# A change to a kernel

A Trainium2 kernel in raw Bass for eight cores. Each change is traced through the code before it is run; then its result is given, and at the end why.

## The inputs

From the reference program:

~~~python
kernel_name = 'mk_metaformer_d1_conv_nhwc384_1a5eb8'
_drawn_inputs = setup_inputs
def setup_inputs(seed: int = 0):
    np.random.seed(seed)
    _w = jnp.asarray
    def _rec_inputs():
        import jax
        import jax.numpy as jnp
        _gk = jax.random.key(seed)
        x = -0.0005963 + 1.001 * jax.random.normal(jax.random.fold_in(_gk, 1), (8, 32, 32, 384), jnp.float32)
        return x
    x = _rec_inputs()
    def _L0_conv_setup():
        import jax, jax.numpy as jnp
        import numpy as np
        B, H, W, DIM = (8, 32, 32, 384)
        HEAD_DIM = 32
        NUM_HEADS = DIM // HEAD_DIM
        ATTN_DIM = NUM_HEADS * HEAD_DIM
        GP_NUM = 20
        key = jax.random.key(seed)
        k1, k2, k3, k4 = jax.random.split(key, 4)
        x = jax.random.normal(k1, (B, H, W, DIM), dtype=jnp.float32)
        W_qkv = jax.random.normal(k2, (DIM, 3 * ATTN_DIM), dtype=jnp.float32) * DIM ** (-0.5)
        gp_w = jax.random.normal(k3, (GP_NUM, DIM), dtype=jnp.float32) * DIM ** (-0.5)
        t_param = jnp.ones((1,), dtype=jnp.float32)
        W_proj = jax.random.normal(k4, (ATTN_DIM, DIM), dtype=jnp.float32) * ATTN_DIM ** (-0.5)
        return {'x': x, 'W_qkv': W_qkv, 'gp_w': gp_w, 't_param': t_param, 'W_proj': W_proj}
    _L0_conv_all = _L0_conv_setup()
    _L0_conv_in = {k: v for k, v in _L0_conv_all.items() if k in ('W_qkv', 'gp_w', 't_param', 'W_proj', )}
    del _L0_conv_all
    def _L0_ffn_setup():
        import jax, jax.numpy as jnp
        import numpy as np
        D_MODEL = 384
        D_FF = 1536
        key = jax.random.key(seed)
        k_x, k1, k2, k3, k4 = jax.random.split(key, 5)
        std = 0.02
        return {'x': jax.random.normal(k_x, (16, 2048, D_MODEL), dtype=jnp.float32), 'c_fc_1': std * jax.random.normal(k1, (1536, 32), dtype=jnp.float32), 'c_fc_2': std * jax.random.normal(k2, (1, 12), dtype=jnp.float32), 'c_proj_1': std * jax.random.normal(k3, (32, 1536), dtype=jnp.float32), 'c_proj_2': std * jax.random.normal(k4, (12, 1), dtype=jnp.float32)}
    _L0_ffn_all = _L0_ffn_setup()
    _L0_ffn_in = {k: v for k, v in _L0_ffn_all.items() if k in ('c_fc_1', 'c_fc_2', 'c_proj_1', 'c_proj_2', )}
    del _L0_ffn_all
    return {
        "x": x,
        "L0_conv_W_qkv": _L0_conv_in["W_qkv"],
        "L0_conv_gp_w": _L0_conv_in["gp_w"],
        "L0_conv_t_param": _L0_conv_in["t_param"],
        "L0_conv_W_proj": _L0_conv_in["W_proj"],
        "L0_ffn_c_fc_1": _L0_ffn_in["c_fc_1"],
        "L0_ffn_c_fc_2": _L0_ffn_in["c_fc_2"],
        "L0_ffn_c_proj_1": _L0_ffn_in["c_proj_1"],
        "L0_ffn_c_proj_2": _L0_ffn_in["c_proj_2"],
    }
def setup_inputs(seed=0):
    import zlib
    import numpy as np
    out = dict(_drawn_inputs(seed))
    spreads = {}
    factors = {'L0_conv_gp_w': 8.0,
     'L0_ffn_c_fc_1': 8.0,
     'L0_ffn_c_fc_2': 8.0,
     'L0_ffn_c_proj_1': 8.0,
     'L0_ffn_c_proj_2': 8.0}
    for name, (base, spread) in spreads.items():
        noise = np.random.default_rng([zlib.crc32(name.encode()), seed]).standard_normal(out[name].shape)
        drawn = base * np.exp(spread * noise) if base else spread * noise
        out[name] = jnp.asarray(drawn.astype(out[name].dtype))
    for name, factor in factors.items():
        out[name] = (out[name] * factor).astype(out[name].dtype)
    return out
~~~

## The kernel

This version passes the check below. Parts that the changes do not touch are left out, as marked.

~~~python
from contextlib import ExitStack
import concourse.bass as bass
from concourse import mybir
F32 = mybir.dt.float32
F32R = mybir.dt.float32r
ALU = mybir.AluOpType
ACT = mybir.ActivationFunctionType
X = mybir.AxisListType.X
P = 128
CORES = 8
TOK, DIM = 1024, 384
HEAD_DIM, GP_NUM, FF = 32, 20, 1536
HEADS = DIM // HEAD_DIM
HG = P // HEAD_DIM
GROUPS = HEADS // HG
KC = DIM // P
TT = TOK // P
CH = 512
NC = TOK // CH
KRON = 32
KIN = DIM // KRON
FB = FF // P
# ... lines 23 to 37 left out
CHUNKS = TT // CHUNK
CW = CHUNK * P
TILE_BANKS = (0, 2)
Z_BANK, H_BANKS, P_BANK = 4, (1, 5, 6, 7), 3
PAIRS, HIDDEN = FB // 2, 12
WIDE = DIM + KRON
BY_HAND = 2
DRAIN = TILES - LAG
# ... lines 46 to 52 stand in the diff
def qk0_bank(what, half):
    return 6 * half + (what == "k")
def xt_bank(t):
    return t if t < 6 else t - 4
def over(first, steps, pieces=6):
    return tuple(first + i * steps // pieces for i in range(pieces))
def every_other(first, steps, pieces=6):
    return tuple(first + 2 * (i * steps // pieces) for i in range(pieces))
# ... lines 61 to 77 left out
W_PART_STEPS, FC1_AT = 7, 9
# ... lines 79 to 112 left out
def splits_at(step):
    return [(what, g, piece) for what in "qkg" for g in range(GROUPS) for piece in range(PIECES)
            if (g > 0 or what == "g") and split_step(what, g, piece) == step]
def metaformer_layer(nc, x, w_qkv, w_proj, w_proj_last, gp_blocks, t_param, fc1, fc2, p1, p2_blocks, p2, out):
    x_t = x.rearrange("(t p) c -> t p c", p=P)
    out_t = out.rearrange("(t p) c -> t p c", p=P)
    with ExitStack() as ctx:
        def sb(name, shape, dt=F32):
            return ctx.enter_context(nc.sbuf_tensor(name, shape, dt))
        def sem(name):
            return ctx.enter_context(nc.semaphore(name))
        wqkv = sb("wqkv", [P, GROUPS, 3, KC, P])
        wproj = sb("wproj", [P, KC, WIDE])
        gpb = sb("gpb", [P, GROUPS, HG * GP_NUM])
        fc1_s = sb("fc1_s", [P, FF], F32R)
        w_last = sb("w_last", [P, WIDE])
        f2_s = sb("f2_s", [P, KIN])
        p1_s = sb("p1_s", [P, FB, KRON])
        p2_s, p2_row = sb("p2_s", [P, DIM]), sb("p2_row", [P, KIN])
        f2_sum, f2_mean = sb("f2_sum", [P, 1]), sb("f2_mean", [P, 1])
        w_sum, w_mean = sb("w_sum", [P, KC]), sb("w_mean", [P, KC])
# ... lines 134 to 140 left out
        attn_t = sb("attn_t", [P, GROUPS, TOK])
# ... lines 142 to 159 left out
        neg_s = sb("neg_s", [P, COPIES, TOK])
        neg_max, row_sum = sb("neg_max", [P, TILES]), sb("row_sum", [P, TILES])
        log_sum, neg_lse = sb("log_sum", [P, TILES]), sb("neg_lse", [P, TILES])
        lse_hi, lse_lo = sb("lse_hi", [TT, P], F32R), sb("lse_lo", [TT, P], F32R)
        attn = sb("attn", [P, RING, TOK])
        csum, crec = sb("csum", [P, TILES]), sb("crec", [P, TILES])
        vc = sb("vc", [P, VALUES, HEAD_DIM])
# ... lines 167 to 173 stand in the diff
        w_rows = w_work[:, 0:KC * DIM].rearrange("p (a i) -> p a i", i=KIN)
        w_halves = w_work[:, KC * DIM:KC * DIM + 6 * KC * KRON].rearrange("p (a i) -> p a i", i=6)
        w_thirds = w_work[:, KC * DIM + 6 * KC * KRON:KC * DIM + 9 * KC * KRON].rearrange("p (a i) -> p a i", i=3)
        w_pair = w_work[:, KC * DIM + 9 * KC * KRON:KC * DIM + 10 * KC * KRON]
        z4 = g_hi[:, :].rearrange("p (t r j) -> p t r j", r=P // KRON, j=KRON)
        g_work = attn_t[:, GROUPS - 1, :]
        g_halves = g_work[:, 0:10 * NT].rearrange("p (a m) -> p a m", a=NT)
# ... lines 181 to 183 left out
        x_work = wqkv[:, 0, :, :, :].rearrange("p w k n -> p (w k n)")
        x_blocks = x_work[:, 0:DIM].rearrange("p (j i) -> p j i", i=KIN)
        x_halves = x_work[:, DIM:DIM + 6 * KRON].rearrange("p (j i) -> p j i", i=6)
        x_thirds = x_work[:, DIM + 6 * KRON:DIM + 9 * KRON].rearrange("p (j i) -> p j i", i=3)
        x_pair = x_work[:, DIM + 9 * KRON:DIM + 10 * KRON]
        part_s = q_src[:, 0:2 * WIDE].rearrange("p (i c) -> p i c", c=WIDE)
        mlp_part = o_s
        spread = kg_src[:, 0:2 * DIM].rearrange("p (i j k) -> p i j k", i=2, k=KIN)
        ps = ctx.enter_context(nc.psum_tensor("ps", [P, 8, CH], F32))
# ... lines 193 to 199 stand in the diff
            sem("last_in"), sem("centred_ok"), sem("x_part_ok"), sem("x_part_step"))
        first_in, wproj_in, w_part_step, wide_ok = sem("first_in"), sem("wproj_in"), sem("w_part_step"), sem("wide_ok")
        ident_ok, const_ok, ones_ok = sem("ident_ok"), sem("const_ok"), sem("ones_ok")
        t_neg, t_exp, t_act, t_dve, fc1_ok = sem("t_neg"), sem("t_exp"), sem("t_act"), sem("t_dve"), sem("fc1_ok")
        x_stat, x_var_ok, x_rstd_ok, xn_ok, xt_mm, xt_ok = (
            sem("x_stat"), sem("x_var_ok"), sem("x_rstd_ok"), sem("xn_ok"), sem("xt_mm"), sem("xt_ok"))
        qk0_mm, qk0_hi, qk0_lo, q0_whole = sem("qk0_mm"), sem("qk0_hi"), sem("qk0_lo"), sem("q0_whole")
        logit0_mm, logit0_ok = sem("logit0_mm"), sem("logit0_ok")
        side_mm, side_free, alt_free = sem("side_mm"), sem("side_free"), sem("alt_free")
        split_hi, q_split, k_split, g_split = sem("split_hi"), sem("q_split"), sem("k_split"), sem("g_split")
        stacked = [sem(f"stacked{h}") for h in range(HG)]
        g_stacked = [sem(f"g_stacked{h}") for h in range(G_SLOTS)]
        g_exp, g_add, g_sum, g_rec, g_ok = sem("g_exp"), sem("g_add"), sem("g_sum"), sem("g_rec"), sem("g_ok")
        s_mm, s_max, s_exp, s_log, lse_ok, lse_hi_ok = (
            sem("s_mm"), sem("s_max"), sem("s_exp"), sem("s_log"), sem("lse_ok"), sem("lse_hi_ok"))
        lse_in = [sem(f"lse_in{h}") for h in range(HG)]
        st_mm, st_exp, gg_mm, a_ok = sem("st_mm"), sem("st_exp"), sem("gg_mm"), sem("a_ok")
        c_ok, vc_ok, av_mm, av_ev = sem("c_ok"), sem("vc_ok"), sem("av_mm"), sem("av_ev")
        attn_in = [sem("attn_in0"), sem("attn_in1")]
        part_ok = sem("part_ok")
        pj_mm, y_ok, y_stat, y_var_ok, y_rstd_ok = (
            sem("pj_mm"), sem("y_ok"), sem("y_stat"), sem("y_var_ok"), sem("y_rstd_ok"))
        z_hi_ok, z4_ok, z_mm, z_ok = sem("z_hi_ok"), sem("z4_ok"), sem("z_mm"), sem("z_ok")
        h_mm, h_ok, p_mm, p_ev, e_mm = sem("h_mm"), sem("h_ok"), sem("p_mm"), sem("p_ev"), sem("e_mm")
        out_ok, spread_ok, fold_ok, last_vc_ok = sem("out_ok"), sem("spread_ok"), sem("fold_ok"), sem("last_vc_ok")
        stored = sem("stored")
        dve_step, pool_step = sem("dve_step"), sem("pool_step")
# ... lines 227 to 233 left out
        def stacked_by(hd):
            g, h = divmod(hd, HG)
            return 6 * 16 * (g + 1) - (3 * 16 if h == 0 else 0)
        def turns_at(s):
            return [item[:3] for item in SIDE if item[3][-1] + 1 == s]
        block = ctx.enter_context(nc.Block())
        @block.sync
# ... lines 241 to 255 stand in the diff
                                 parts[r][rows, :].bitcast(F32)).then_inc(signal, 16)
            def rows_of(hd):
                return slice(HEAD_DIM * (hd % HG), HEAD_DIM * (hd % HG + 1))
            def stack_q(hd, places=range(3)):
                stack((q_hi, q_hi, q_lo), q_st, rows_of(hd), hd % HG, stacked[hd % HG], places)
            def stack_k(hd, places=range(3)):
                stack((k_hi, k_lo, k_hi), k_st, rows_of(hd), hd % HG, stacked[hd % HG], places)
            def restack_q(hd):
                sp.wait_ge(q_split, hd // HG)
                sp.wait_ge(st_mm, TT * (hd - HG + 1))
                stack_q(hd)
            def restack_k(hd):
                sp.wait_ge(k_split, hd // HG)
                stack_k(hd)
            def stack_g(hd):
                sp.wait_ge(g_split, hd // HG + 1)
                if hd >= G_SLOTS:
                    sp.wait_ge(gg_mm, TT * (hd - G_SLOTS + 1))
                stack((g_hi, g_hi, g_lo), ga_st, rows_of(hd), hd % G_SLOTS, g_stacked[hd % G_SLOTS])
                stack((g_hi, g_lo, g_hi), gb_st, rows_of(hd), hd % G_SLOTS, g_stacked[hd % G_SLOTS])
            def load_lse(hd):
                for r, part in enumerate((lse_hi, lse_lo)):
                    if r == 0:
                        sp.wait_ge(lse_hi_ok, hd + 1)
                    else:
                        wait_taken(sp, "lse", hd, 0)
# ... lines 282 to 287 stand in the diff
                                 o_s[HEAD_DIM * c:HEAD_DIM * (c + 1), hd % 2, :]).then_inc(last_attn[c] if hd == HEADS - 1 else attn_in[hd % 2], 16)
            def load_last(_):
                sp.wait_ge(wide_ok, 1)
                for c in range(AV_PARTS):
                    sp.dma_start(w_last[HEAD_DIM * c:HEAD_DIM * (c + 1), DIM:WIDE],
                                 wproj[P - HEAD_DIM:P, KC - 1, DIM:WIDE]).then_inc(last_in, 16)
            def stack_first_q(half, signal):
                cols = slice(half * CH, (half + 1) * CH)
                sp.wait_ge(qk0_hi, qk0_count("q", half))
                for r, part in enumerate((q_hi, q_hi, q_lo)):
                    if part is q_lo:
                        sp.wait_ge(qk0_lo, qk0_count("q", half))
                    sp.dma_start(q_st[HEAD_DIM * r:HEAD_DIM * (r + 1), 0, cols].bitcast(F32),
                                 part[rows_of(0), cols].bitcast(F32)).then_inc(signal, 16)
            def stack_both(hd):
                stack_q(hd)
                stack_k(hd)
            stack_first_q(0, first_in)
            sp.wait_ge(qk0_hi, qk0_count("k", 1))
# ... lines 307 to 315 stand in the diff
                sp.dma_start(dst, src).then_inc(weights_in, 16)
            jobs = []
            for hd in range(HEADS):
                g = hd // HG
                if g > 0:
                    passed = TT * (hd - HG) + TT + LAG
                    jobs.append((max(split_step("q", g, PIECES - 1) + 1, passed), restack_q, hd))
                    jobs.append((max(split_step("k", g, PIECES - 1) + 1, passed + 0.1), restack_k, hd))
# ... lines 324 to 328 left out
            jobs.append((LAG + 0.2, stack_both, HG - 1))
            for _, job, hd in sorted(jobs, key=lambda j: j[0]):
                job(hd)
            def store(a, b):
                sp.dma_start(out_t[a:b].rearrange("t p c -> p t c"), y[:, a:b, 0:DIM]).then_inc(stored, 16)
            for c in range(CHUNKS - 1):
                sp.wait_ge(out_ok, CHUNK * (c + 1))
                store(CHUNK * c, CHUNK * (c + 1))
            for t in range(TT - CHUNK, TT):
                sp.wait_ge(out_ok, t + 1)
                store(t, t + 1)
            sp.wait_ge(stored, 16 * (CHUNKS - 1 + CHUNK))
        @block.gpsimd
        def _(pool):
# ... lines 343 to 351 left out
            pool.tensor_tensor(fold_half[:, :, :], ident[:, 0:2 * KRON].rearrange("p (r j) -> p r j", r=2),
                               ident[:, 2 * KRON:P].rearrange("p (r j) -> p r j", r=2), ALU.add).then_inc(fold_ok, 1)
            pool.wait_ge(fold_ok, 1)
            pool.tensor_tensor(fold[:, :], fold_half[:, 0, :], fold_half[:, 1, :], ALU.add).then_inc(fold_ok, 1)
            pool.memset(gw[:, :, :], 0.0).then_inc(const_ok, 1)
            pool.memset(ones[:, :], 1.0).then_inc(const_ok, 1)
            for t in range(TT):
                pool.wait_ge(x_stat, t + 1)
                pool.tensor_tensor(x_var[:, t:t + 1], x_stats_s[:, t, 7:8], eps1[:, :], ALU.add).then_inc(x_var_ok, 1)
# ... lines 361 to 372 stand in the diff
                cols = slice(piece * PIECE, (piece + 1) * PIECE)
                pool.tensor_copy(hi[:, cols], whole[:, cols]).then_inc(split_hi, 1)
                splits[0] += 1
                pool.wait_ge(split_hi, splits[0])
                last = pool.tensor_tensor(lo[:, cols], whole[:, cols], hi[:, cols].bitcast(F32), ALU.subtract)
                if piece == PIECES - 1:
                    last.then_inc(done, 1)
# ... lines 380 to 395 left out
            def w_part(n):
                if n == 0:
                    pool.wait_ge(wproj_in, 16 * 2)
                    pool.wait_ge(xt_mm, TT)
                    pool.tensor_tensor(w_blocks, wproj[:, :, 0:DIM].rearrange("p k (j i) -> p k j i", i=KIN),
                                       f2_s[:, :].unsqueeze(1).unsqueeze(1).broadcast_to([P, KC, KRON, KIN]),
                                       ALU.mult).then_inc(w_part_step, 1)
                    return
                pool.wait_ge(w_part_step, n)
                m = wproj[:, :, DIM:WIDE]
                if n == 1:
                    pool.tensor_tensor(w_halves, w_rows[:, :, 0:6], w_rows[:, :, 6:12], ALU.add).then_inc(w_part_step, 1)
                elif n == 2:
                    pool.tensor_tensor(w_thirds, w_halves[:, :, 0:3], w_halves[:, :, 3:6], ALU.add).then_inc(w_part_step, 1)
                elif n == 3:
                    pool.tensor_tensor(w_pair, w_thirds[:, :, 0], w_thirds[:, :, 1], ALU.add).then_inc(w_part_step, 1)
                elif n == 4:
                    pool.tensor_tensor(m, w_pair.rearrange("p (k j) -> p k j", k=KC),
                                       w_thirds[:, :, 2].rearrange("p (k j) -> p k j", k=KC), ALU.add).then_inc(w_part_step, 1)
                elif n == 5:
                    pool.wait_ge(centred_ok, 3)
                    pool.tensor_tensor(w_mean[:, :], w_sum[:, :], f2_mean[:, :].broadcast_to([P, KC]),
                                       ALU.mult).then_inc(w_part_step, 1)
# ... lines 419 to 421 left out
            def weigh_g(g, these):
                n = these.stop - these.start
                pool.tensor_tensor(gw[:, these, 0:GP_NUM], gw[:, these, 0:GP_NUM],
                                   grec[:, these].unsqueeze(2).broadcast_to([P, n, GP_NUM]), ALU.mult).then_inc(g_ok, 1)
            def x_part(t, n):
                if t == 0 and n == 0:
                    wait_taken(pool, "v", 0, 1)
                    pool.wait_ge(centred_ok, 2)
# ... lines 430 to 432 left out
                if n == 0:
                    if t > 0:
                        pool.wait_ge(x_part_ok, t)
                    pool.tensor_tensor(x_blocks, y[:, t, 0:DIM].rearrange("p (j i) -> p j i", i=KIN),
                                       f2_s[:, :].unsqueeze(1).broadcast_to([P, KRON, KIN]), ALU.mult).then_inc(x_part_step, 1)
                elif n == 1:
                    pool.tensor_tensor(x_halves, x_blocks[:, :, 0:6], x_blocks[:, :, 6:12], ALU.add).then_inc(x_part_step, 1)
                elif n == 2:
                    pool.tensor_tensor(x_thirds, x_halves[:, :, 0:3], x_halves[:, :, 3:6], ALU.add).then_inc(x_part_step, 1)
                elif n == 3:
                    pool.tensor_tensor(x_pair, x_thirds[:, :, 0], x_thirds[:, :, 1], ALU.add).then_inc(x_part_step, 1)
                elif n == 4:
                    pool.tensor_tensor(z, x_pair, x_thirds[:, :, 2], ALU.add).then_inc(x_part_step, 1)
                elif n == 5:
                    pool.tensor_tensor(mean_part[:, t:t + 1], x_stats_s[:, t, 6:7], f2_sum[:, :],
                                       ALU.mult).then_inc(x_part_step, 1)
# ... lines 449 to 452 left out
            for s in range(STEPS):
                if s % TT == 0 and 0 < s <= TILES:
# ... lines 455 to 457 left out
                    pool.tensor_tensor(neg_lse[:, cols], neg_max[:, cols], log_sum[:, cols],
                                       ALU.subtract).then_inc(lse_ok, 1)
                j = s - LAG
                if 0 <= j < TILES - 1:
# ... lines 462 to 467 left out
                            wait_taken(pool, "v", g, part)
                    if j >= VALUES:
                        pool.wait_ge(av_mm, j - VALUES + 1)
                    pool.wait_ge(c_ok, j + 1)
                    first = m * P + h * HEAD_DIM
                    pool.tensor_tensor(vc[:, j % VALUES, :], v_s[:, g % 2, first:first + HEAD_DIM],
                                       crec[:, j:j + 1].broadcast_to([P, HEAD_DIM]), ALU.mult).then_inc(vc_ok, 1)
# ... lines 475 to 485 stand in the diff
                    g, w = GW_ADD.index(s), gw[:, :, 0:GP_NUM]
                    adds = ((g_halves, w[:, :, 0:10], w[:, :, 10:20]), (g_fifths, g_halves[:, :, 0:5], g_halves[:, :, 5:10]),
                            (g_pairs, g_fifths[:, :, 0:2], g_fifths[:, :, 2:4]), (g_four, g_pairs[:, :, 0], g_pairs[:, :, 1]))
                    pool.wait_ge(g_exp, g + 2)
                    for n, (total, a, b) in enumerate(adds):
                        if n > 0:
                            pool.wait_ge(g_add, len(adds) * (g - 1) + n)
                        pool.tensor_tensor(total, a, b, ALU.add).then_inc(g_add, 1)
                    pool.wait_ge(g_add, len(adds) * g)
                    pool.tensor_tensor(gsum[:, :], g_four, g_fifths[:, :, 4], ALU.add).then_inc(g_sum, 1)
# ... lines 496 to 501 left out
                for what, g, t in turns_at(s):
                    if what == "proj":
                        wait_taken(pool, what, g, t)
                        pool.wait_ge(x_part_ok, t + 1)
                        if g == GROUPS - 1:
                            pool.wait_ge(part_ok, shares().index((0, t)) + 1)
                        pool.tensor_tensor(y[:, t, :], y[:, t, :], part_s[:, shares().index((g, t)) % 2, :],
                                           ALU.add).then_inc(part_ok, 1)
                for what, g, piece in splits_at(s):
                    split_piece(what, g, piece)
            for t in range(TT):
                pool.wait_ge(y_stat, t + 1)
                pool.tensor_tensor(y_var[:, t:t + 1], y_stats_s[:, t, 7:8], eps2[:, :], ALU.add).then_inc(y_var_ok, 1)
                pool.wait_ge(y_var_ok, t + 1)
# ... lines 516 to 526 stand in the diff
            def take_x(t):
                act.wait_ge(xt_mm, t + 1)
                act.copy(xn_t[:, :, t * P:(t + 1) * P],
                         ps[:, xt_bank(t), 0:DIM].rearrange("p (k n) -> p k n", k=KC)).then_inc(xt_ok, 1)
            def take_qk0(what, part):
                half = slice(part * CH, (part + 1) * CH)
                act.wait_ge(qk0_mm, qk0_count(what, part))
                if what == "q":
                    act.mul(q_hi[:, half], ps[:, qk0_bank("q", part), :], SCALE).then_inc(qk0_hi, 1)
                else:
                    act.copy(k_hi[:, half], ps[:, qk0_bank("k", part), :]).then_inc(qk0_hi, 1)
# ... lines 538 to 549 stand in the diff
            act.wait_ge(t_exp, 1)
            act.activation(tpar[:, 3:4], tpar[:, 2:3], ACT.Ln, bias=1.0).then_inc(t_act, 1)
            take_qk0("k", 1)
            act.wait_ge(qk0_hi, qk0_count("k", 1))
            act.dma_start(k_st[2 * HEAD_DIM:SPLIT, 0, :].bitcast(F32), k_hi[0:HEAD_DIM, :].bitcast(F32)).then_inc(first_in, 16)
            def exp_g(these):
                act.activation(gw[:, these, 0:GP_NUM], gw[:, these, 0:GP_NUM], ACT.Exp, scale=tpar[:, 6:7]).then_inc(g_exp, 1)
            take_qk0("q", 1)
            act.mul(q_src[:, CH:TOK], ps[:, qk0_bank("q", 1), :], SCALE).then_inc(q0_whole, 1)
# ... lines 559 to 561 left out
            def side(what, g, part):
                half = slice(part * CH, (part + 1) * CH)
# ... lines 564 to 584 left out
                elif what == "proj":
                    n = shares().index((g, part))
                    if n == 0:
                        act.wait_ge(q_split, GROUPS - 1)
                        wait_taken(act, "logit", GROUPS - 1, 1)
                    if n >= 2:
                        act.wait_ge(part_ok, n - 1)
                    act.copy(part_s[:, n % 2, :], side_ps[:, 0:WIDE]).then_inc(done, 1)
            def log_sums(hd):
                cols = slice(TT * hd, TT * (hd + 1))
                act.wait_ge(s_exp, TT * (hd + 1))
                act.activation(log_sum[:, cols], row_sum[:, cols], ACT.Ln).then_inc(s_log, 1)
            def exp_products(j):
                act.wait_ge(st_mm, j + 1)
# ... lines 599 to 606 stand in the diff
            for s in range(STEPS):
                for turn in turns_at(s):
                    side(*turn)
                if s == TT:
                    log_sums(0)
                if s < TILES:
                    act.wait_ge(s_max, s + 1)
# ... lines 614 to 660 left out
        def _(pe):
            pe.wait_ge(ident_ok, 1)
            def transpose_x(t):
                pe.wait_ge(xn_ok, t + 1)
                if xt_bank(t) != t:
                    pe.wait_ge(xt_ok, xt_bank(t) + 1)
                for k in range(KC):
# ... lines 668 to 675 stand in the diff
                    mm = pe.matmul(ps[:, qk0_bank(what, first * P // CH), at:at + 2 * P], wqkv[:, 0, "qk".index(what), k, :],
                                   xn_t[:, k, tok], start=(k == 0), stop=(k == KC - 1))
                if at + 2 * P == CH:
                    mm.then_inc(qk0_mm, 1)
# ... lines 680 to 697 stand in the diff
                w = HG * GP_NUM
                for i in range(4):
                    t = 4 * part + i
                    mm = pe.matmul(ps[:, bank, i * w:(i + 1) * w], q_src[:, t * P:(t + 1) * P], gpb[:, g, :],
# ... lines 702 to 712 stand in the diff
                    if turn < NC:
                        pe.wait_ge(logit0_ok, turn + 1)
                    else:
                        pe.wait_ge(freed(turn), turns_before(turn))
                if what in ("q", "k"):
                    if (what, part, piece) == ("q", 0, 0):
                        pe.wait_ge(qkv_in, 16 * g)
                    w = CH // 2
                    for i in range(2 * KC * piece // pieces, 2 * KC * (piece + 1) // pieces):
                        c, k = divmod(i, KC)
                        first = part * CH + c * w
                        mm = pe.matmul(side_ps[:, c * w:(c + 1) * w], wqkv[:, g, "qk".index(what), k, :], xn_t[:, k, first:first + w],
                                       start=(k == 0), stop=(k == KC - 1))
                elif what == "v":
                    if turn == side_turn("v", 0, 0) and piece == 0:
                        pe.wait_ge(v_in, 16)
                    for n in range(4 * KC * piece // pieces, 4 * KC * (piece + 1) // pieces):
                        i, k = divmod(n, KC)
                        t = 4 * part + i
                        mm = pe.matmul(side_ps[:, i * P:(i + 1) * P], xn_t[:, k, t * P:(t + 1) * P],
                                       wqkv[:, g, 2, k, :],
# ... lines 734 to 738 left out
                elif what == "g":
                    if part == 0:
                        pe.wait_ge(g_ok, g + 1 if g == 0 else g + 2)
                    elif g == 0:
                        pe.wait_ge(g_ok, 2)
# ... lines 744 to 747 left out
                elif what == "proj":
# ... lines 749 to 755 left out
                    mm = pe.matmul(side_ps[:, cols], attn_t[:, k, part * P:(part + 1) * P], wproj[:, k, cols],
                                   start=(n == 0), stop=(k == share_of(g)[-1]))
                else:
                    pe.wait_ge(lse_ok, g + 1)
# ... lines 760 to 762 left out
            def scores(s):
# ... lines 764 to 773 left out
                for c in range(NC):
                    mm = pe.matmul(ps[:, s_bank(s) + c, :], q_st[0:SPLIT, h, t * P:(t + 1) * P],
                                   k_st[0:SPLIT, h, c * CH:(c + 1) * CH], start=True, stop=True)
                mm.then_inc(s_mm, 1)
            def transposed(j):
# ... lines 779 to 789 left out
                for c in range(NC):
                    mm = pe.matmul(ps[:, st_bank(j) + c, :], k_st[:, h, m * P:(m + 1) * P], q_st[:, h, c * CH:(c + 1) * CH],
                                   start=True, stop=True)
                mm.then_inc(st_mm, 1)
            def group_weights(j):
# ... lines 795 to 806 left out
                for c in range(NC):
                    mm = pe.matmul(ps[:, gg_bank(j) + c, :], ga_st[:, slot, m * P:(m + 1) * P],
                                   gb_st[:, slot, c * CH:(c + 1) * CH], start=True, stop=True)
                mm.then_inc(gg_mm, 1)
            def project_early(t):
# ... lines 812 to 818 left out
                pe.matmul(ps[:, TILE_BANKS[t], 0:WIDE], attn_t[rows, KC - 1, t * P:(t + 1) * P], wproj[rows, KC - 1, :],
# ... lines 820 to 836 left out
            for s in range(STEPS):
# ... lines 838 to 854 left out
                for turn, (what, g, part, at) in enumerate(SIDE):
                    for piece, its_step in enumerate(at):
                        if its_step == s:
                            side(turn, what, g, part, piece, len(at))
            def project(t):
# ... lines 860 to 863 left out
                if not alone:
                    pe.matmul(here, attn_t[:, 1, tok], wproj[:, 1, :], start=True, stop=False)
                pe.wait_ge(last_attn[t * P // AV_W], 16)
                pe.matmul(here, attn_t[:, KC - 1, tok], wproj[:, KC - 1, :], start=alone, stop=True).then_inc(pj_mm, 1)
# ... lines 868 to 882 left out
            def hidden_pair(q):
# ... lines 884 to 888 left out
                for i in range(2):
                    f = 2 * n + i
                    mm = pe.matmul(ps[:, H_BANKS[q % len(H_BANKS)], i * CW:(i + 1) * CW], fc1_s[:, f * P:(f + 1) * P],
# ... lines 892 to 917 left out
            def stay_awake(n):
                for _ in range(n):
                    pe.matmul(ps[:, H_BANKS[1], :], fc1_s[:, 0:P], fc1_s[:, 0:CH], start=True, stop=True)
            pe.wait_ge(fc1_ok, 3)
# ... lines 922 to 945 left out
        def _(dve):
# ... lines 947 to 952 left out
            def step(ins):
                mark(ins)
                settle()
            def norm_x(t):
                dve.wait_ge(x_rstd_ok, t + 1)
                dve.tensor_scalar(xn[:, t, :], y[:, t, 0:DIM], x_stats_s[:, t, 6:7], x_rstd[:, t:t + 1],
                                  ALU.subtract, ALU.mult).then_inc(xn_ok, 1)
# ... lines 960 to 970 stand in the diff
            dve.wait_ge(t_neg, 1)
            dve.tensor_tensor(tpar[:, 1:2], tpar[:, 0:1], tpar[:, 7:8], ALU.min).then_inc(t_dve, 1)
            def rest_of_qk0(n):
                what, part = QK0[n]
                half, side_ps = slice(part * CH, (part + 1) * CH), ps[:, qk0_bank(what, part), :]
                dve.wait_ge(qk0_hi, n + 1)
                if what == "q":
                    dve.scalar_tensor_tensor(q_lo[:, half], side_ps, SCALE, q_hi[:, half].bitcast(F32),
                                             ALU.mult, ALU.subtract).then_inc(qk0_lo, 1)
                else:
                    dve.tensor_tensor(k_lo[:, half], side_ps, k_hi[:, half].bitcast(F32),
                                      ALU.subtract).then_inc(qk0_lo, 1)
            def sum_g(these):
                step(dve.tensor_reduce(gsum[:, these], gw[:, these, 0:GP_NUM], X, ALU.add))
                dve.reciprocal(grec[:, these], gsum[:, these]).then_inc(g_rec, 1)
            def take_logits(part, bank, taken):
                w = NT // 2
                these = slice(w * part, w * (part + 1))
                logits = ps[:, bank, 0:w * GP_NUM].rearrange("p (a m) -> p a m", m=GP_NUM)
                step(dve.tensor_reduce(gmax[:, these], logits, X, ALU.max))
                dve.tensor_tensor(gw[:, these, 0:GP_NUM], logits,
                                  gmax[:, these].unsqueeze(2).broadcast_to([P, w, GP_NUM]),
                                  ALU.subtract).then_inc(taken, 1)
# ... lines 994 to 1012 stand in the diff
            dve.tensor_tensor(q_lo[:, CH:TOK], q_src[:, CH:TOK], q_hi[:, CH:TOK].bitcast(F32),
                              ALU.subtract).then_inc(qk0_lo, 1)
            def side(what, g, part):
                turn = side_turn(what, g, part)
                side_ps, done = ps[:, side_bank(turn), :], freed(turn)
                if what == "logit":
                    wait_turn(dve, what, g, part)
                    take_logits(part, side_bank(turn), done)
                elif (what, g, part) == ("g", 0, 1):
                    wait_turn(dve, what, g, part)
                    dve.tensor_copy(kg_src[:, part * CH:(part + 1) * CH], side_ps).then_inc(done, 1)
# ... lines 1024 to 1031 left out
            for s in range(STEPS):
                j = s - LAG
                if s < TILES:
# ... lines 1035 to 1037 left out
                    dve.tensor_scalar(neg_s[:, s % COPIES, :], wide(s_bank(s)), -1.0, 3.4e38, ALU.mult, ALU.min,
# ... lines 1039 to 1046 left out
                if 0 <= j < TILES:
# ... lines 1048 to 1050 left out
                    dve.tensor_tensor_reduce(a, wide(gg_bank(j)), a, 1.0, 1e-8, ALU.mult, ALU.add,
                                             csum[:, j:j + 1]).then_inc(a_ok, 1)
                if j == TILES - 1:
                    dve.wait_ge(a_ok, TILES)
                    dve.wait_ge(av_mm, TILES - VALUES)
                    first = (TT - 1) * P + (HG - 1) * HEAD_DIM
                    step(dve.reciprocal(crec[:, j:j + 1], csum[:, j:j + 1]))
                    dve.tensor_scalar(vc[:, j % VALUES, :], v_s[:, (GROUPS - 1) % 2, first:first + HEAD_DIM],
                                      crec[:, j:j + 1], None, ALU.mult).then_inc(last_vc_ok, 1)
# ... lines 1060 to 1067 left out
            def z_hi(t):
                dve.wait_ge(y_rstd_ok, t + 1)
                dve.tensor_scalar(z4[:, t, 0:2, :], y[:, t, DIM:WIDE].unsqueeze(1).broadcast_to([P, 2, KRON]),
                                  y_rstd[:, t:t + 1], None, ALU.mult).then_inc(z_hi_ok, 1)
            def z_lo(t):
                dve.wait_ge(z_hi_ok, t + 1)
                dve.scalar_tensor_tensor(z4[:, t, 2:4, :], y[:, t, DIM:WIDE].unsqueeze(1).broadcast_to([P, 2, KRON]),
                                         y_rstd[:, t:t + 1], z4[:, t, 0:2, :].bitcast(F32),
                                         ALU.mult, ALU.subtract).then_inc(z4_ok, 1)
            dve.wait_ge(part_ok, len(shares()))
            for t in range(TT):
                dve.wait_ge(pj_mm, t + 1)
                dve.tensor_tensor(y[:, t, :], ps[:, TILE_BANKS[t % len(TILE_BANKS)], 0:WIDE], y[:, t, :],
                                  ALU.add).then_inc(y_ok, 1)
# ... lines 1082 to 1092 left out
            for c in range(FOLDED // CHUNK):
                tiles = range(CHUNK * c, CHUNK * (c + 1))
                for t in tiles:
# ... lines 1096 to 1098 left out
                    dve.tensor_tensor(spread[:, t % 2, :, :],
                                      ps[:, TILE_BANKS[t % len(TILE_BANKS)], 0:KRON].unsqueeze(2).broadcast_to([P, KRON, KIN]),
                                      p2_row[:, :].unsqueeze(1).broadcast_to([P, KRON, KIN]), ALU.mult).then_inc(spread_ok, 1)
                for t in tiles:
                    dve.wait_ge(spread_ok, t + 1)
                    dve.tensor_tensor(y[:, t, 0:DIM], spread[:, t % 2, :, :].rearrange("p j k -> p (j k)"), y[:, t, 0:DIM],
                                      ALU.add).then_inc(out_ok, 1)
            for t in range(FOLDED, TT):
                dve.wait_ge(e_mm, t + 1)
                dve.tensor_tensor(y[:, t, 0:DIM], ps[:, TILE_BANKS[t % len(TILE_BANKS)], 0:DIM], y[:, t, 0:DIM],
                                  ALU.add).then_inc(out_ok, 1)
def kernel(x, L0_conv_W_qkv, L0_conv_gp_w, L0_conv_t_param, L0_conv_W_proj,
# ... lines 1111 to 1117 left out
    gp = np.asarray(L0_conv_gp_w).reshape(GROUPS, HG, GP_NUM, HEAD_DIM)
    blocks = np.zeros((HG, HEAD_DIM, GROUPS, HG, GP_NUM), gp.dtype)
# ... lines 1120 to 1124 left out
    arrays = {
        "w_qkv": np.ascontiguousarray(
            np.asarray(L0_conv_W_qkv).reshape(KC, P, 3, GROUPS, P).transpose(1, 3, 2, 0, 4)),
        "w_proj": rows(L0_conv_W_proj),
        "w_proj_last": np.ascontiguousarray(np.tile(np.asarray(L0_conv_W_proj)[DIM - HEAD_DIM:], (AV_PARTS, 1))),
        "gp_blocks": blocks.reshape(P, GROUPS, HG * GP_NUM),
        "t_param": np.ascontiguousarray(np.broadcast_to(np.asarray(L0_conv_t_param).reshape(1, 1), (P, 1))),
        "fc1": np.ascontiguousarray(np.tile(np.asarray(L0_ffn_c_fc_1).T, (4, 1))),
# ... lines 1133 to 1146 left out
~~~

## The check

Each version is built for the chip and then run in the instruction-level simulator with its race detector on. The run must end, and the outputs must be finite and agree with the reference within bounds. A version can fail by a data race, a semaphore race, a deadlock, NaN or inf, wrong values, a read of memory that it has not written, or a refusal by the build. The simulator fills memory that was never written with NaN and refuses most reads of bytes that still belong to an earlier tile.

## Change 1, to the kernel above

~~~diff
--- before.py
+++ after.py
@@ -46,7 +46,7 @@
 FILL = LAG - 1
 assert FILL % 3 == 0
 LOGIT_BANKS = (SIDE_BANK, AV_BANK)
-WARM = (12, 4, 6)
+WARM = (12, 2, 5, 3)
 QK0 = (("q", 0), ("k", 0), ("k", 1), ("q", 1))
 def qk0_count(what, half):
     return QK0.index((what, half)) + 1
@@ -167,7 +167,7 @@
         o_s = sb("o_s", [P, 2, AV_W])
         attn_flat = attn[:, :, :].rearrange("p r n -> p (r n)")
         xn = attn_flat[:, 0:TT * DIM].rearrange("p (t c) -> p t c", c=DIM)
-        fc1_raw = attn_flat[:, TT * DIM:TT * DIM + FF]
+        fc1_raw = attn_t[:, :, :].rearrange("p g n -> p (g n)")[:, CH:CH + FF]
         hidden_s = attn_flat[:, 0:HIDDEN * CH].rearrange("p (f n) -> p f n", n=CH)
         w_work = attn_flat[:, 0:3 * TOK]
         w_blocks = w_work[:, 0:KC * DIM].rearrange("p (k j i) -> p k j i", k=KC, i=KIN)
@@ -193,7 +193,7 @@
         def wide(bank):
             return ps[:, bank:bank + NC, :].rearrange("p a n -> p (a n)")
         x_loaded = [sem(f"x_loaded{i}") for i in range(TT)]
-        qk0_in, qkv_in, v_in, fc1_in = sem("qk0_in"), sem("qkv_in"), sem("v_in"), sem("fc1_in")
+        wq_in, wk_in, qkv_in, v_in, fc1_in = sem("wq_in"), sem("wk_in"), sem("qkv_in"), sem("v_in"), sem("fc1_in")
         gp_in, weights_in, t_in = sem("gp_in"), sem("weights_in"), sem("t_in")
         last_attn = [sem(f"last_attn{c}") for c in range(AV_PARTS)]
         last_in, centred_ok, x_part_ok, x_part_step = (
@@ -241,15 +241,15 @@
         def _(sp):
             for t in range(0, TT, 2):
                 sp.dma_start(y[:, t, 0:DIM], x_t[t]).then_inc(x_loaded[t], 16)
+                if t == 0:
+                    sp.dma_start(wqkv[:, 0, 0, :, :], w_qkv[:, 0, 0, :, :]).then_inc(wq_in, 16)
             sp.wait_ge(const_ok, 2)
             sp.dma_start(k_st[SPLIT:AUG, :, :].bitcast(F32), ones[:, :]).then_inc(ones_ok, 16)
             for t in (TT - 2, TT - 1):
                 sp.wait_ge(x_loaded[t], 16)
-            sp.dma_start(wqkv[:, 0, 2, :, :], w_qkv[:, 0, 2, :, :]).then_inc(v_in, 16)
-            sp.dma_start(fc1_raw, fc1).then_inc(fc1_in, 16)
             sp.dma_start(f2_s[:, :], fc2).then_inc(wproj_in, 16)
             sp.dma_start(wproj[:, :, 0:DIM], w_proj).then_inc(wproj_in, 16)
-            sp.dma_start(wqkv[:, 1, :, :, :], w_qkv[:, 1, :, :, :]).then_inc(qkv_in, 16)
+            sp.dma_start(wqkv[:, 0, 2, :, :], w_qkv[:, 0, 2, :, :]).then_inc(v_in, 16)
             def stack(parts, dst, rows, slot, signal, places=range(3)):
                 for r in places:
                     sp.dma_start(dst[HEAD_DIM * r:HEAD_DIM * (r + 1), slot, :].bitcast(F32),
@@ -282,6 +282,8 @@
                     sp.dma_start(q_st[SPLIT + r:SPLIT + r + 1, hd % HG, :].bitcast(F32).rearrange("o (t n) -> o t n", n=P),
                                  part[:, :].bitcast(F32)).then_inc(lse_in[hd % HG], 16)
             def load_attn(hd):
+                if hd == 0:
+                    sp.wait_ge(fc1_ok, 3)
                 sp.wait_ge(av_ev, hd + 1)
                 for c in range(BY_HAND * P // AV_W if hd == HEADS - 1 else 0, AV_PARTS):
                     sp.dma_start(attn_t[rows_of(hd), hd // HG, c * AV_W:(c + 1) * AV_W],
@@ -307,9 +309,11 @@
             stack((k_hi, k_lo, k_hi), k_st, rows_of(0), 0, first_in, (0,))
             sp.wait_ge(qk0_lo, qk0_count("k", 1))
             stack((k_hi, k_lo, k_hi), k_st, rows_of(0), 0, first_in, (1,))
+            sp.dma_start(fc1_raw, fc1).then_inc(fc1_in, 16)
             stack_first_q(1, stacked[0])
-            for hd in (1, 2):
-                stack_both(hd)
+            stack_both(1)
+            sp.dma_start(wqkv[:, 1, :, :, :], w_qkv[:, 1, :, :, :]).then_inc(qkv_in, 16)
+            stack_both(2)
             sp.dma_start(wqkv[:, 2, :, :, :], w_qkv[:, 2, :, :, :]).then_inc(qkv_in, 16)
             for dst, src in ((w_last[:, 0:DIM], w_proj_last), (p1_s[:, :, :], p1),
                              (p2_s[:, :], p2_blocks), (p2_row[:, :], p2)):
@@ -361,12 +365,9 @@
                 pool.wait_ge(x_var_ok, t + 1)
                 pool.tensor_tensor(x_rstd[:, t:t + 1], x_var[:, t:t + 1], minus_half[:, :],
                                    ALU.pow).then_inc(x_rstd_ok, 1)
-            pool.wait_ge(fc1_in, 16)
-            pool.tensor_copy(fc1_s[:, :], fc1_raw).then_inc(fc1_ok, 1)
-            pool.wait_ge(fc1_ok, 1)
             def rest_of_fc1(r):
                 rows_r = slice(KRON * r, KRON * (r + 1))
-                pool.tensor_tensor(fc1_s[rows_r, :], attn_flat[rows_r, TT * DIM:TT * DIM + FF],
+                pool.tensor_tensor(fc1_s[rows_r, :], fc1_raw[rows_r, :],
                                    fc1_s[rows_r, :].bitcast(F32), ALU.subtract).then_inc(fc1_ok, 1)
             splits = [0]
             def split(whole, hi, lo, piece, done):
@@ -475,11 +476,14 @@
                 if s == 0:
                     pool.wait_ge(g_rec, 1)
                     weigh_g(0, slice(0, NT // 2))
-                    pool.wait_ge(g_ok, 1)
+                if s == FC1_AT:
+                    pool.wait_ge(fc1_in, 16)
+                    pool.tensor_copy(fc1_s[:, :], fc1_raw).then_inc(fc1_ok, 1)
+                    pool.wait_ge(fc1_ok, 1)
                     rest_of_fc1(1)
                     pool.wait_ge(fc1_ok, 2)
-                if s == FC1_AT:
-                    pool.wait_ge(lse_ok, 1)
+                if s == FC1_AT + 1:
+                    pool.wait_ge(split_hi, splits[0])
                     rest_of_fc1(3)
                     pool.wait_ge(fc1_ok, 3)
                 if s in GW_ADD:
@@ -516,11 +520,10 @@
                 pool.tensor_tensor(y_rstd[:, t:t + 1], y_var[:, t:t + 1], minus_half[:, :], ALU.pow).then_inc(y_rstd_ok, 1)
         @block.scalar
         def _(act):
-            for t in (1, 3):
+            for t in range(1, TT, 2):
                 act.dma_start(y[:, t, 0:DIM], x_t[t]).then_inc(x_loaded[t], 16)
-            act.dma_start(wqkv[:, 0, 0:2, :, :], w_qkv[:, 0, 0:2, :, :]).then_inc(qk0_in, 16)
-            for t in (5, 7):
-                act.dma_start(y[:, t, 0:DIM], x_t[t]).then_inc(x_loaded[t], 16)
+                if t == 1:
+                    act.dma_start(wqkv[:, 0, 1, :, :], w_qkv[:, 0, 1, :, :]).then_inc(wk_in, 16)
             act.dma_start(tpar[:, 0:1], t_param).then_inc(t_in, 16)
             act.dma_start(gpb[:, :, :], gp_blocks).then_inc(gp_in, 16)
             act.preload_act_table_set("natural_log_exp_and_others")
@@ -538,12 +541,13 @@
             def take_q0_whole(half):
                 act.wait_ge(qk0_lo, qk0_count("q", half))
                 act.mul(q_src[:, half * CH:(half + 1) * CH], ps[:, qk0_bank("q", half), :], SCALE).then_inc(q0_whole, 1)
-            for t in range(TT - 2):
+            for t in range(4):
                 take_x(t)
             take_qk0("q", 0)
-            take_x(TT - 2)
+            take_x(4)
             take_qk0("k", 0)
-            take_x(TT - 1)
+            for t in range(5, TT):
+                take_x(t)
             take_q0_whole(0)
             act.wait_ge(t_dve, 1)
             act.activation(tpar[:, 2:3], tpar[:, 1:2], ACT.Exp).then_inc(t_exp, 1)
@@ -599,8 +603,6 @@
                 if j == 0:
                     act.wait_ge(wide_ok, 1)
                     act.wait_ge(xt_mm, TT)
-                if j == 3:
-                    act.wait_ge(fc1_ok, 3)
                 if j >= RING:
                     act.wait_ge(av_mm, j - RING + 1)
                 act.activation(attn[:, j % RING, :], wide(st_bank(j)), ACT.Exp).then_inc(st_exp, 1)
@@ -668,8 +670,8 @@
                     mm = pe.transpose(ps[:, xt_bank(t), k * P:(k + 1) * P], xn[:, t, k * P:(k + 1) * P], ident[:, :])
                 mm.then_inc(xt_mm, 1)
             def qk0(what, first):
-                if what == "q" and first == 0:
-                    pe.wait_ge(qk0_in, 16)
+                if first == 0:
+                    pe.wait_ge(wq_in if what == "q" else wk_in, 16)
                 pe.wait_ge(xt_ok, first + 2)
                 tok, at = slice(first * P, (first + 2) * P), first * P % CH
                 for k in range(KC):
@@ -680,18 +682,20 @@
             def keep_awake(n):
                 for _ in range(n):
                     pe.matmul(ps[:, TT - 1, 0:P], ident[:, :], ident[:, :], start=True, stop=True)
-            for t, n in enumerate(WARM):
-                keep_awake(n)
+            for t in range(2):
+                keep_awake(WARM[t])
                 transpose_x(t)
+            keep_awake(WARM[2])
             qk0("q", 0)
             qk0("k", 0)
+            transpose_x(2)
             transpose_x(3)
+            keep_awake(WARM[3])
+            qk0("q", 2)
             transpose_x(4)
-            qk0("q", 2)
-            transpose_x(5)
             qk0("k", 2)
-            transpose_x(6)
-            transpose_x(7)
+            for t in (5, 6, 7):
+                transpose_x(t)
             qk0("k", 4)
             qk0("k", 6)
             def logits(g, part, bank):
@@ -702,11 +706,11 @@
                                    start=True, stop=True)
                 return mm
             qk0("q", 4)
+            qk0("q", 6)
             pe.wait_ge(gp_in, 16)
             pe.wait_ge(q0_whole, 1)
             pe.wait_ge(qk0_lo, qk0_count("k", 1))
             logits(0, 0, LOGIT_BANKS[0]).then_inc(logit0_mm, 1)
-            qk0("q", 6)
             def side(turn, what, g, part, piece, pieces):
                 side_ps = ps[:, side_bank(turn), :]
                 if piece == 0:
@@ -960,11 +964,13 @@
             for t in range(TT):
                 dve.wait_ge(x_loaded[t], 16)
                 mark(dve.bn_stats(x_stats_s[:, t, 0:6], y[:, t, 0:DIM]))
-                if t >= 2:
-                    norm_x(t - 2)
+                if t >= 3:
+                    norm_x(t - 1)
                 settle()
                 dve.bn_aggr(x_stats_s[:, t, 6:8], x_stats_s[:, t, 0:6]).then_inc(x_stat, 1)
-            norm_x(TT - 2)
+                if t == 1:
+                    norm_x(0)
+                    norm_x(1)
             norm_x(TT - 1)
             dve.wait_ge(t_in, 16)
             dve.tensor_scalar(tpar[:, 7:8], tpar[:, 0:1], -1.0, None, ALU.mult).then_inc(t_neg, 1)
@@ -994,19 +1000,20 @@
             def take_logits0(part):
                 dve.wait_ge(logit0_mm, part + 1)
                 take_logits(part, LOGIT_BANKS[part], logit0_ok)
-            for n in range(len(QK0) - 1):
-                rest_of_qk0(n)
+            rest_of_qk0(0)
+            rest_of_qk0(1)
+            dve.wait_ge(wproj_in, 16 * 2)
+            dve.tensor_reduce(f2_sum[:, :], f2_s[:, :], X, ALU.add).then_inc(centred_ok, 1)
+            dve.wait_ge(centred_ok, 1)
+            dve.tensor_scalar(f2_mean[:, :], f2_sum[:, :], 1.0 / DIM, None, ALU.mult).then_inc(centred_ok, 1)
+            dve.tensor_reduce(w_sum[:, :], wproj[:, :, 0:DIM], X, ALU.add).then_inc(centred_ok, 1)
+            rest_of_qk0(2)
             dve.wait_ge(t_act, 1)
             dve.scalar_tensor_tensor(tpar[:, 4:5], tpar[:, 0:1], 0.0, tpar[:, 3:4], ALU.max, ALU.add).then_inc(t_dve, 1)
             dve.wait_ge(t_dve, 2)
             dve.tensor_scalar(tpar[:, 5:6], tpar[:, 4:5], SCALE, None, ALU.mult).then_inc(t_dve, 1)
             dve.wait_ge(t_dve, 3)
             dve.reciprocal(tpar[:, 6:7], tpar[:, 5:6]).then_inc(t_dve, 1)
-            dve.wait_ge(wproj_in, 16 * 2)
-            dve.tensor_reduce(f2_sum[:, :], f2_s[:, :], X, ALU.add).then_inc(centred_ok, 1)
-            dve.wait_ge(centred_ok, 1)
-            dve.tensor_scalar(f2_mean[:, :], f2_sum[:, :], 1.0 / DIM, None, ALU.mult).then_inc(centred_ok, 1)
-            dve.tensor_reduce(w_sum[:, :], wproj[:, :, 0:DIM], X, ALU.add).then_inc(centred_ok, 1)
             dve.wait_ge(const_ok, 1)
             take_logits0(0)
             dve.wait_ge(q0_whole, NC)
~~~

### Trace

1. Hunks in order.
 - WARM becomes four counts.
 - fc1_raw moves from the attn ring to attn_t, flat columns 512..2047.
 - qk0_in splits into wq_in and wk_in.
 - SP: the wq load moves early; v and fc1 loads move; the qkv group 1 load moves after stack_both(1); load_attn(0) waits on fc1_ok 3.
 - Pool: the fc1 copy moves from the prologue to step FC1_AT = 9, rest_of_fc1(3) to step 10.
 - ACT: x loads for t = 1,3,5,7, wk load after t = 1; take_x is reordered; the fc1_ok wait at j == 3 goes.
 - PE: transposes and qk0 calls are reordered.
 - DVE: norm_x is reordered; the f2/w_sum block moves before rest_of_qk0(2).

2. fc1_raw bytes. attn_t is [P, 3, 1024], so flat columns 512..2047 are group 0 columns 512..1023 and all of group 1. Group 2 (columns 2048..3071) is g_work, untouched by the overlap. The size is FF = 1536, and 512 + 1536 = 2048. The shape [P, 1536] matches fc1, which the old fc1_raw also received. The dtype is F32, as attn was.

3. Who else writes attn_t groups 0 and 1? load_attn(hd) writes attn_t[rows_of(hd), hd//4, ...]. The first is hd = 0, and it now waits fc1_ok 3, before any part of group 0 is written. All printed load_attn calls share the SP queue, so later heads follow in issue order, and a DMA cannot start before its sequencer passes the wait. BY_HAND touches only the last head, in group 2. Lines 134-159 could define other views of attn_t; they are not printed. Who reads attn_t? PE proj, after attention data arrives. Closed by `sp.wait_ge(fc1_ok, 3)`.

4. Does fc1_ok reach 3 before load_attn(0) blocks SP in a cycle? The increments are the Pool copy (1), rest(1) (2) and rest(3) (3), at Pool steps 9 and 10. Pool step 9 waits fc1_in 16, an SP DMA issued before stack_first_q(1), in the prologue. Pool step 10 waits `split_hi >= splits[0]`, Pool's own count, which is already issued. load_attn(0) also waits av_ev 1, which needs head 0 complete: about TT + LAG = 8 + LAG steps and more. FILL = LAG-1 is divisible by 3, so LAG is 4, 7 or more. Pool at s = 9 still needs c_ok for j = 9 - LAG - 1 products, none of which depends on load_attn(0). Restacks for hd 4 onward sit at passed = TT + LAG and later, and the heads before them were stacked in the prologue or at LAG + 0.2. Jobs sorted behind load_attn(0) are therefore later than what steps 9 and 10 need. No cycle.

5. The wait `split_hi, splits[0]` in Pool step 10: why is it there? Formerly lse_ok 1 was the wait, ordering rest_of_fc1 against the previous Pool work. rest_of_fc1(3) reads fc1_s rows 96-127, written by the copy on the same partitions, and `pool.wait_ge(fc1_ok, 1)` at step 9 already covers the copy. The splits wait is trivially ordered: the increments come from Pool itself, and split_piece has already waited for each. Harmless.
 Was `pool.wait_ge(g_ok, 1)` at step 0 needed by others? It sat before rest_of_fc1(1), which touches different memory. weigh_g(0, first half) incremented g_ok; later increments follow from Pool weigh_g. PE waits g_ok 1 and 2. With the wait gone, could two g_ok increments from Pool be in flight unordered? PE waits `g_ok, g + 1 if g == 0`, meaning 1. Both come from the same engine queue, which is strict FIFO per the Trainium skill's GPSIMD page per core, and the instruction completes when all cores are done; the core finishing order is in order. The second half's weigh_g waits g_rec 2, in unprinted lines 496-501. Both are Pool increments in program order, like wide use of x_var_ok and split_hi. Closed as same-engine ordered.

6. fc1_s consumers. PE `pe.wait_ge(fc1_ok, 3)` stands at the tail. Value 3 requires copy, rest(1) and rest(3). rest(1) writes rows 32-63, rest(3) rows 96-127. All are before s = 10's end. Is fc1_s aliased elsewhere before step 9? It has its own sb; the printed lines show no alias.

7. The removed ACT wait `j == 3: fc1_ok 3` protected attn ring slots holding old fc1_raw at flat 3072..4607, i.e. slots 3 and 4. Now the ring holds xn (flat 0..3071, slots 0-2), guarded by xt_mm TT at j == 0, and w_work (0..3071), guarded by wide_ok 1. Slot 3 onward has no alias in the prologue. Closed.

8. w_part writes w_blocks over xn with xt_mm TT: unchanged.

9. SP x loads and weights. x loads t = 0,2,4,6 on SP and 1,3,5,7 on ACT, with all eight covered. wq_in gets 16 from wqkv[:,0,0], wk_in 16 from wqkv[:,0,1], v_in from wqkv[:,0,2]. PE qk0 waits the right one when first == 0; later calls follow the same queue. x_work overwrites wqkv group 0 much later, guarded by "v" turns and centred_ok. Side g ≥ 1 waits `qkv_in, 16 * g`: group 1 is 16, group 2 is 32, both loads sharing one semaphore.

10. Does sharing qkv_in race? Formerly group 1's load was issued before the stacks and group 2's after; both were in flight with no wait between either. PE waits for 16 could be met by group 2's engine completions mixed with group 1's. The Trainium skill's DMA page says two DMAs in flight on one semaphore may fill the count early. Now the interval is shorter: only stack_both(2) lies between. stack_both(2) has no wait in its printed stack calls, except any in unprinted parts of stack (lines 250-255 area shows none). Issue order does not settle completion order there by itself, but the gap is immaterial: PE's first group 1 turn comes after PE logit and v work, and the arrangement of two increments on one queue is unaltered in kind by the move. This is the weakest point of the queue edits, noted and not a new pairing.

11. PE prologue banks. xt_bank gives 0..5, then 6→2, 7→3. qk0 banks: q0 = 0, k0 = 1, q1 = 6, k1 = 7. keep_awake uses bank 7.
 - First trip: transposes 0 and 1 fill banks 0 and 1. qk0("q",0) waits xt_ok 2, so ACT has emptied both before q0 writes bank 0 columns 0-255 and k0 bank 1.
 - Middle: transposes 2 and 3 go to banks 2 and 3. qk0("q",2) waits xt_ok 4, finishes bank 0 and gives qk0_mm = 1. Transpose 4 goes to bank 4. qk0("k",2) gives qk0_mm = 2.
 - Last: transpose 6 reuses bank 2 after xt_ok 3, transpose 7 bank 3 after xt_ok 4. k4/k6 fill bank 7 (waits xt_ok 6 and 8), qk0_mm = 3; q4/q6 fill bank 6, qk0_mm = 4.
 The order q0, k0, k1, q1 equals QK0. keep_awake(3) in bank 7 precedes k1 on PE, and no other engine reads bank 7 until qk0_mm 3.

12. ACT against that: take_x 0-3, q0 (qk0_mm 1), take_x 4 (xt_mm 5), k0 (qk0_mm 2), take_x 5-7. q,2 needs xt_ok 4, which ACT gives before blocking on q0. k,2 needs xt_ok 4. Transposes 5-7 need xt_ok 4 at most. k,4 needs 6 and k,6 needs 8, given by the last loop. No cycle.

13. DVE norm order: t = 1 gives norm 0 and 1; t = 3..7 gives 2..6; then 7. That is 0..7, each once, so the xn_ok counts fit. norm_x(1) waits x_rstd_ok 2, which needs x_stat 2, incremented by the bn_aggr just above; Pool raises it with no fc1 wait in its way.

14. DVE's moved wproj block waits wproj_in 32. SP issues those loads after const_ok 2, ones and x loads 6 and 7, none depending on DVE's rest_of_qk0(2). SP later waits qk0_lo 3, which DVE gives after the block. ACT's t_dve 1 was given before. No cycle. centred_ok still runs 1, 2, 3.

15. logits(0,0) after q,6: it still waits q0_whole 1 and qk0_lo 3. LOGIT_BANKS' numbers lie in left-out lines. If the bank is 7, qk0_lo 3 means DVE has finished k1; delaying the logits only adds PE-ordered work. ACT's q1 needs qk0_mm 4, now given without waiting on the logits, which loosens the chain.

16. Operands: fc1_raw[rows_r, :] starts at partitions 32 and 96, equal for inputs and output. Pool touches no PSUM. fc1 is read as F32 and written to F32R by copy and subtract as before the move.

17. Weighing: no printed line opens a fault. The riskiest new access is the fc1 load into attn_t groups 0 and 1, closed by `sp.wait_ge(fc1_ok, 3)` ahead of load_attn(0); its liveness rests on Pool steps 9 and 10 not needing head 0's attention store. The remaining doubt is a left-out view of attn_t. The forecast is a pass.

Verdict before the run: it passes the check (chance of passing: 84 in 100).

### Result

The version failed with a semaphore race.

~~~text
SemaphoreRace: PE (I-2207) waits for semaphore $110 qkv_in >= 16, which can be met by SP (I-85) (incremented it to 16) and also by SP (I-92) (incremented it to 32): on hardware the wait may pass after either.
~~~

## Trying a fix

Step 10 met this pairing and dismissed it: PE's `qkv_in >= 16` is for group 1, yet SP's group 2 load, whose count makes 32, is unordered after group 1's. SP must wait for 16 before issuing group 2; this also suits any left-out use of the total.

~~~diff
--- before.py
+++ after.py
@@ -315,4 +315,5 @@
             sp.dma_start(wqkv[:, 1, :, :, :], w_qkv[:, 1, :, :, :]).then_inc(qkv_in, 16)
             stack_both(2)
+            sp.wait_ge(qkv_in, 16)
             sp.dma_start(wqkv[:, 2, :, :, :], w_qkv[:, 2, :, :, :]).then_inc(qkv_in, 16)
             for dst, src in ((w_last[:, 0:DIM], w_proj_last), (p1_s[:, :, :], p1),
~~~

Group 2's increments now come after the 16 that PE counts, so none of them can stand in for a late part of group 1. The totals 16 and 32 stay. The new wait depends only on a load already issued, so it adds no cycle. The remaining risk is a second fault hidden behind this one, likely around the moved fc1 load or in left-out lines that use `attn_t`. Chance of passing: 84 in 100.

The patched version passed the check.

The run confirms that the wait for 16 clears the reported race; the patched version was not run on a chip. It adds more order than needed: SP's group 2 load and every later SP DMA now wait for group 1 to land. "SP must wait for 16" is too strong: a semaphore of its own for each load would also do. "Any left-out use" is a guess at lines not shown.

## Why change 1 failed

The rule that decides is in the Trainium skill's DMA page: while two DMAs on one semaphore are in flight, a wait for the first one's count is unsafe, since the later one's early engine completions can fill the count before the earlier has landed. A run on the chip could give wrong values, with PE multiplying by part-loaded `wqkv[:, 1, ...]`; not run. In the passing kernel `qk0_hi` and `qk0_lo` waits stood between the loads, but in the printed lines none of them depends on group 1's load having landed or on PE's wait for it. Why the detector did not report that kernel is therefore not shown.

The trace in hindsight. Step 10 said that the loads were formerly issued with "no wait between either". That is false: `stack_first_q(0, first_in)` and `stack_first_q(1, stacked[0])` with their `qk0_hi` and `qk0_lo` waits, `sp.wait_ge(qk0_hi, qk0_count("k", 1))` and `sp.wait_ge(qk0_lo, qk0_count("k", 1))` lay between. The move takes those waits away, and the run reports the pair only after the move, so "not a new pairing" was no ground for passing it. None of those waits named `qkv_in`; the patched version's wait does.

"The gap is immaterial: PE's first group 1 turn comes after" is no argument either. A late PE wait orders nothing between two SP increments. Listing SP instructions between the two `qkv_in` loads, before and after, would have shown six bare DMAs after the move, and before it waits of which none is for group 1's load.

Step 5 credits the GPSIMD page with a strict FIFO per core, which the TensorE page states; the GPSIMD page says that consecutive Pool instructions are no barrier between Q7 cores. No fault was reported there. Step 4 is off in its count: with `j = s - LAG`, Pool's product at s = 9 would be j = 9 - LAG, and with LAG = 13 there is none, so no wait for `c_ok` either; the result did not turn on it. Step 17's "no printed line opens a fault" contradicts step 10's own citation.

To carry over. When a DMA that shares a semaphore with another is moved on its queue, list the waits left between the two issues; unless one proves that the first has landed, or that the wait for its count has passed, or the waiting engine already knows by another wait that the first has landed, a wait for the first count can be met by the second, and such a wait between the loads or a semaphore each cures it.
